# A change to a kernel

A Trainium2 kernel in Tile for eight cores. Each change is traced through the code before it is run; then its result is given, and at the end why.

## The inputs

From the reference program:

~~~python
kernel_name = 'mk_conv_seq_d2_conv_nchw128_84f03d'
~~~

The reference program's inputs, by name, type and shape, before any split over the cores:

~~~text
x: bfloat16 [4, 128, 64, 64]
L0_conv_norm_w: bfloat16 [128]
L0_conv_norm_b: bfloat16 [128]
L0_conv_qkv_w: bfloat16 [384, 128]
L0_conv_qkv_b: bfloat16 [384]
L0_conv_proj_w: bfloat16 [128, 128]
L0_conv_proj_b: bfloat16 [128]
L1_conv_w1: bfloat16 [128, 128, 3, 3]
L1_conv_alpha1: bfloat16 [1]
L1_conv_gamma1: bfloat16 [128]
L1_conv_beta1: bfloat16 [128]
L1_conv_w2: bfloat16 [128, 128, 3, 3]
L1_conv_alpha2: bfloat16 [1]
L1_conv_gamma2: bfloat16 [128]
L1_conv_beta2: bfloat16 [128]
~~~

## The kernel

This version passes the check below.

~~~python
import contextlib
import numpy as np
import concourse.bass as bass
from concourse import mybir
from concourse.kernels.custom_comms.operand import get_peer_info
from concourse.libnrt import PhysicalAddress, logical_to_physical_core_id
F32 = mybir.dt.float32
BF16 = mybir.dt.bfloat16
ACTF = mybir.ActivationFunctionType
ALU = mybir.AluOpType
NCHUNK = 4
CH = 512
NKB = 32
DV = 3072
EPS = 1e-5
SC = 32.0 ** -0.5
SAFE = 33.5
KIF = 22
GROUPS8 = [list(range(8))]
def input_shard_spec():
    return {"x": (("core_a", "core_b"), None, None, None)}
def _consts(nc):
    p = np.arange(128)
    ident = np.eye(128, dtype=np.float32)
    grp = (p[:, None] // 16 == p[None, :] // 16).astype(np.float32) / 16.0
    sel = np.zeros((128, 3), np.float32)
    for r in range(8):
        sel[2 * r, 0] = -0.125
        sel[2 * r + 1, 1] = 0.125
        sel[2 * r, 2] = 0.125
    head = (p[:, None] // 32 == np.arange(4)[None, :]).astype(np.float32)
    allc = np.concatenate([ident, grp, sel, head], axis=1)
    return nc.inline_tensor(allc, name="const_pack")
def kernel(tc, ins, outs):
    nc = tc.nc
    x = ins["x"]
    out = outs[0]
    V, S, T, G = nc.vector, nc.scalar, nc.tensor, nc.gpsimd
    const_d = _consts(nc)
    mk_d = nc.inline_tensor(np.tile(np.array([[0.0, 1.0], [1.0, 0.0]], np.float32)[:, None, :], (1, 128, 1)), name="mk_tab")
    pid = nc.sync.partition_id()
    half_sp = pid % 2
    with (
        tc.sbuf_pool(name="persist", bufs=1) as pp,
        tc.sbuf_pool(name="work", bufs=2) as wp,
        tc.sbuf_pool(name="pexp", bufs=5) as ep,
        tc.psum_pool(name="ps", bufs=1) as ps,
    ):
        PE, POOL = mybir.EngineType.PE, mybir.EngineType.Pool
        xt = pp.tile([128, 4096], BF16, name="xt")
        xo = pp.tile([128, 2048], BF16, name="xo")
        xf = x[0].rearrange("c h w -> c (h w)")
        cpk = pp.tile([128, 263], F32, name="cpk")
        wqkv = pp.tile([128, 3, 128], BF16, name="wqkv")
        wproj = pp.tile([128, 128], BF16, name="wproj")
        vr = pp.tile([16, 128], BF16, name="vr")
        alr = pp.tile([1, 2], BF16, name="alr")
        mk = pp.tile([128, 2], F32, name="mk")
        w1r = pp.tile([128, 1152], BF16, name="w1r")
        w2r = pp.tile([128, 1152], BF16, name="w2r")
        def row(r, ap, eng=nc.gpsimd):
            eng.dma_start(out=vr[r : r + 1, :], in_=ap.rearrange("(o c) -> o c", o=1))
        for i in range(4):
            nc.sync.dma_start(out=xt[:, i * 1024 : (i + 1) * 1024], in_=xf[:, i * 1024 : (i + 1) * 1024])
        nc.sync.dma_start(out=cpk[:], in_=const_d[:, :])
        nc.sync.dma_start(out=wqkv[:], in_=ins["L0_conv_qkv_w"].rearrange("(t o) c -> o t c", t=3))
        row(0, ins["L0_conv_norm_w"])
        row(1, ins["L0_conv_norm_b"])
        nc.gpsimd.dma_start(out=vr[2:5, :], in_=ins["L0_conv_qkv_b"].rearrange("(t c) -> t c", t=3))
        xs = x[0, :, bass.ds(half_sp * 32, 32), :].rearrange("c h w -> c (h w)")
        nc.sync.dma_start(out=xo[:], in_=xs)
        row(5, ins["L0_conv_proj_b"])
        row(6, ins["L1_conv_gamma1"])
        row(7, ins["L1_conv_beta1"])
        row(8, ins["L1_conv_gamma2"])
        row(9, ins["L1_conv_beta2"])
        nc.gpsimd.dma_start(out=alr[:, 0:1], in_=ins["L1_conv_alpha1"].rearrange("(a o) -> a o", o=1))
        nc.gpsimd.dma_start(out=alr[:, 1:2], in_=ins["L1_conv_alpha2"].rearrange("(a o) -> a o", o=1))
        nc.sync.dma_start(out=wproj[:], in_=ins["L0_conv_proj_w"][:, :])
        nc.sync.dma_start(out=w1r[:], in_=ins["L1_conv_w1"].rearrange("o i a b -> o (i a b)"))
        nc.sync.dma_start(out=w2r[:], in_=ins["L1_conv_w2"].rearrange("o i a b -> o (i a b)"))
        nc.sync.dma_start(out=mk[:], in_=mk_d[bass.ds(half_sp, 1), :, :].rearrange("a p f -> (a p) f"))
        pidv = nc.vector.partition_id()
        partner = (pidv // 2) * 2 + (1 - pidv % 2)
        identf = cpk[:, 0:128]
        grpf = cpk[:, 128:256]
        sel = cpk[0:16, 256:259]
        warm = pp.tile([1, 2], F32, name="warm")
        V.memset(warm[:], 0.0)
        S.preload_act_table_set("natural_log_exp_and_others")
        S.activation(out=warm[:, 1:2], in_=warm[:, 0:1], func=ACTF.Exp)
        ones = pp.tile([128, 32], BF16, name="ones")
        V.memset(ones[:], 1.0)
        onesr = pp.tile([1, 128], BF16, name="onesr")
        V.memset(onesr[:], 1.0)
        wdat = pp.tile([128, 512], BF16, name="wdat")
        V.memset(wdat[:], 0.0)
        grp_one = pp.tile([4, 1], F32, name="grp_one")
        V.memset(grp_one[:], 1.0)
        headb = pp.tile([128, 4], BF16, name="headb")
        ident = pp.tile([128, 128], BF16, name="ident")
        S.copy(out=ident[:], in_=identf)
        V.tensor_copy(out=headb[:], in_=cpk[:, 259:263])
        def psa(nm="sa"):
            return ps.tile([128, 2048], F32, name=nm, tag="sa")
        def psb(nm="sb"):
            return ps.tile([128, 1024], F32, name=nm, tag="sb")
        def misc(nm="misc"):
            return ps.tile([128, 512], F32, name=nm, tag="misc")
        st = pp.tile([128, 6, 6], F32, name="st")
        mea = pp.tile([128, 2], F32, name="mea")
        meb = pp.tile([128, 2], F32, name="meb")
        junk = pp.tile([128, 1024], BF16, name="junk")
        for i, s0 in enumerate((0, 512, 1024, 2560, 3072, 3584)):
            V.bn_stats(out=st[:, i, :], in_=xt[:, s0 : s0 + 512])
        S.activation(out=junk[:], in_=xt[:, 1536:2560], func=ACTF.Copy, scale=1.0 / 4096.0, accum_out=meb[:, 0:1])
        S.activation(out=junk[:], in_=xt[:, 1536:2560], func=ACTF.Square, scale=1.0 / 64.0, accum_out=meb[:, 1:2])
        V.bn_aggr(out=mea[:], in_=st[:].rearrange("p a b -> p (a b)"))
        V.scalar_tensor_tensor(out=mea[:, 1:2], in0=mea[:, 0:1], scalar=mea[:, 0:1], in1=mea[:, 1:2], op0=ALU.mult, op1=ALU.add)
        me = pp.tile([128, 2], F32, name="me")
        V.scalar_tensor_tensor(out=me[:], in0=mea[:], scalar=DV / 4096.0, in1=meb[:], op0=ALU.mult, op1=ALU.add)
        wU = pp.tile([128, 384], BF16, name="wU")
        wS = pp.tile([128, 384], BF16, name="wS")
        wpT = pp.tile([128, 128], BF16, name="wpT")
        vf = pp.tile([128, 10], F32, name="vf")
        alf = pp.tile([128, 2], F32, name="alf")
        kT = [pp.tile([128, 4096], BF16, name=f"kT{p}") for p in range(2)]
        qT = [pp.tile([128, 2048], BF16, name=f"qT{p}") for p in range(2)]
        va = pp.tile([128, NKB, 128], BF16, name="va")
        qbias = pp.tile([128, 1], F32, name="qbias")
        gs = pp.tile([128, 2], F32, name="gs")
        gBb = pp.tile([128, 1], BF16, name="gBb")
        xpad = pp.tile([128, 68, 66], BF16, name="xpad")
        h1 = pp.tile([128, 34, 66], BF16, name="h1")
        cw = [pp.tile([128, 9, 128], BF16, name=f"cw{j}") for j in range(2)]
        qbs = [pp.tile([128, 1152], BF16, name=f"wqb{j}") for j in range(2)]
        qfs = [pp.tile([128, 1152], F32, name=f"wq{j}") for j in range(2)]
        pb = pp.tile([128, 1], F32, name="pb")
        bnp = pp.tile([128, 2, 4], F32, name="bnp")
        bst = [pp.tile([128, 6, 6], F32, name=f"bst{j}") for j in range(2)]
        y1 = [pp.tile([128, 512], F32, name=f"y1_{j}") for j in range(3)]
        ye = pp.tile([128, 256], F32, name="ye")
        halo_s = pp.tile([128, 256], BF16, name="halo_s")
        halo_r = pp.tile([128, 8, 256], BF16, name="halo_r")
        pieces = ((0, 256), (256, 512), (512, 1024), (1024, 2048))
        gat = [pp.tile([128, 8, q1 - q0], BF16, name=f"gat{k}") for k, (q0, q1) in enumerate(pieces)]
        def rsqrt(dst, src):
            S.activation(out=dst, in_=src, func=ACTF.Ln)
            S.activation(out=dst, in_=dst, func=ACTF.Exp, scale=-0.5)
        region = contextlib.ExitStack()
        region.enter_context(tc.manual_schedule(engines={PE, POOL}))
        if True:
            def keep_warm(bank, n, w=512):
                for _ in range(n):
                    T.matmul(bank[:, 0:w], lhsT=wdat[:, 0:128], rhs=wdat[:, 0:w], start=True, stop=True)
            wb = psa("warmup")
            keep_warm(wb, 20)
            mt = ps.tile([128, 1024], BF16, name="mt", tag="misc")
            for t in range(3):
                T.transpose(mt[:, t * 128 : (t + 1) * 128], wqkv[:, t, :], ident[:])
            S.copy(out=wU[:], in_=mt[:, 0:384])
            mv5 = ps.tile([128, 1024], BF16, name="mv5", tag="sb")
            T.transpose(mv5[:, 0:5], vr[0:5, :], ident[0:5, 0:5])
            V.tensor_copy(out=vf[:, 0:5], in_=mv5[:, 0:5])
            gst = ps.tile([128, 512], F32, name="gst", tag="acc")
            T.matmul(gst[:, 0:2], lhsT=grpf, rhs=me[:], start=True, stop=True)
            keep_warm(wb, 7)
            V.tensor_copy(out=gs[:], in_=gst[:, 0:2])
            nvg = pp.tile([128, 6], F32, name="nvg")
            V.scalar_tensor_tensor(out=nvg[:, 0:1], in0=gs[:, 0:1], scalar=gs[:, 0:1], in1=gs[:, 1:2], op0=ALU.mult, op1=ALU.subtract)
            V.tensor_scalar(out=nvg[:, 1:2], in0=nvg[:, 0:1], scalar1=-1.0, scalar2=0.0, op0=ALU.mult, op1=ALU.max)
            V.tensor_scalar_add(out=nvg[:, 2:3], in0=nvg[:, 1:2], scalar1=EPS)
            rsqrt(nvg[:, 3:4], nvg[:, 2:3])
            V.tensor_scalar_mul(out=nvg[:, 4:5], in0=nvg[:, 3:4], scalar1=vf[:, 0:1])
            V.tensor_scalar_mul(out=wS[:, 128:256], in0=wU[:, 128:256], scalar1=nvg[:, 4:5])
            V.tensor_scalar_mul(out=wS[:, 0:128], in0=wU[:, 0:128], scalar1=nvg[:, 4:5])
            V.scalar_tensor_tensor(out=nvg[:, 0:1], in0=gs[:, 0:1], scalar=nvg[:, 4:5], in1=vf[:, 1:2], op0=ALU.mult, op1=ALU.subtract)
            V.tensor_scalar_mul(out=gBb[:], in0=nvg[:, 0:1], scalar1=-1.0)
            V.tensor_scalar_mul(out=wS[:, 256:384], in0=wU[:, 256:384], scalar1=nvg[:, 4:5])
            flat = [t_[:].rearrange("p a b -> p (a b)") for t_ in gat]
            sqk, pslow, ptr, sqq = flat[3][:, 0:4096], flat[3][:, 4096:8192], flat[2], flat[1]
            G.memset(xpad[:, 0:36, :], 0.0)
            G.memset(h1[:], 0.0)
            def even_odd(t_, i, o, n=2):
                return t_[:, i * 512 : (i + 1) * 512].rearrange("p (a o k) -> p a o k", a=2, o=2)[:, :, o, :]
            def square(dst, src, i):
                cols = slice(i * 512, (i + 1) * 512)
                G.tensor_mul(out=dst[:, cols], in0=src[:, cols], in1=src[:, cols])
            flag = pp.tile([1, 1], mybir.dt.int32, name="flag")
            def guard():
                m = misc()
                for b in range(48):
                    src = sqk[:, b * 128 : (b + 1) * 128] if b < 32 else sqq[:, (b - 32) * 128 : (b - 31) * 128]
                    T.matmul(m[:, 4 * b : 4 * b + 4], lhsT=src, rhs=headb[:], start=True, stop=True)
                    if b % 16 == 15:
                        yield
                mxn = pp.tile([128, 8], F32, name="mxn")
                V.tensor_reduce(out=mxn[:, 0:4], in_=m[:, 0:128].rearrange("p (b h) -> p h b", h=4), axis=mybir.AxisListType.X, op=ALU.max)
                V.tensor_reduce(out=mxn[:, 4:8], in_=m[:, 128:192].rearrange("p (b h) -> p h b", h=4), axis=mybir.AxisListType.X, op=ALU.max)
                yield "evac"
                m = misc()
                for j in range(2):
                    T.transpose(m[0:4, j * 128 : (j + 1) * 128], mxn[:, 4 * j : 4 * j + 4], identf)
                kq = pp.tile([4, 4], F32, name="kq")
                V.tensor_reduce(out=kq[:, 0:2], in_=m[0:4, 0:256].rearrange("p (j t) -> p j t", j=2), axis=mybir.AxisListType.X, op=ALU.max)
                V.tensor_mul(out=kq[:, 2:3], in0=kq[:, 0:1], in1=kq[:, 1:2])
                V.tensor_scalar(out=kq[:, 3:4], in0=kq[:, 2:3], scalar1=(SAFE / SC) ** 2, scalar2=0.0, op0=ALU.is_le, op1=ALU.add)
                yield "evac"
                m = misc()
                T.matmul(m[0:1, 0:1], lhsT=kq[:, 3:4], rhs=grp_one[:], start=True, stop=True)
                V.tensor_scalar(out=flag[:], in0=m[0:1, 0:1], scalar1=3.5, scalar2=0.0, op0=ALU.is_ge, op1=ALU.add)
                yield "evac"
            def make_k(i):
                m = misc()
                T.matmul(m[:], lhsT=wS[:, 128:256], rhs=xt[:, i * 512 : (i + 1) * 512], start=True, stop=True)
                V.tensor_copy(out=kT[0][:, i * 512 : (i + 1) * 512], in_=m[:])
                V.tensor_copy(out=even_odd(kT[1][64:128], i, 1), in_=even_odd(kT[0][0:64], i, 1))
                V.tensor_copy(out=even_odd(kT[1][0:64], i, 0), in_=even_odd(kT[0][64:128], i, 0))
                square(sqk, kT[0], i)
                yield
            def make_q(i, tile=None):
                m = misc() if tile is None else tile
                cols = slice(i * 512, (i + 1) * 512)
                T.matmul(m[:, 0:512], lhsT=wS[:, 0:128], rhs=xo[:, cols], start=True, stop=True)
                V.tensor_scalar_add(out=qT[0][:, cols], in0=m[:, 0:512], scalar1=qbias[:])
                V.tensor_copy(out=qT[1][64:128, cols], in_=qT[0][0:64, cols])
                V.tensor_copy(out=qT[1][0:64, cols], in_=qT[0][64:128, cols])
                square(sqq, qT[0], i)
                yield
            def make_v(i):
                m = misc()
                for j in range(4):
                    kb = 4 * i + j
                    T.matmul(m[:, j * 128 : (j + 1) * 128], lhsT=xt[:, kb * 128 : (kb + 1) * 128], rhs=wS[:, 256:384], start=True, stop=True)
                V.tensor_copy(out=va[:, 4 * i : 4 * i + 4, :], in_=m[:].rearrange("p (a b) -> p a b", a=4))
                yield
            def quant():
                m = misc()
                T.matmul(m[:, 0:2], lhsT=onesr[:], rhs=alr[:], start=True, stop=True)
                V.tensor_copy(out=alf[:], in_=m[:, 0:2])
                V.reciprocal(out=bnp[:, :, 0], in_=alf[:])
                neg = pp.tile([128, 2], F32, name="neg")
                V.tensor_scalar_mul(out=neg[:], in0=bnp[:, :, 0], scalar1=-1.0)
                V.tensor_max(out=neg[:], in0=neg[:], in1=bnp[:, :, 0])
                V.tensor_mul(out=bnp[:, :, 1], in0=neg[:], in1=alf[:])
                V.tensor_mul(out=neg[:], in0=neg[:], in1=neg[:])
                V.tensor_scalar_mul(out=bnp[:, :, 2], in0=neg[:], scalar1=64.0 * EPS)
                for j in range(2):
                    wr = (w1r, w2r)[j]
                    q = qfs[j]
                    E = G
                    E.tensor_scalar(out=q[:], in0=wr[:], scalar1=bnp[:, j, 0:1], scalar2=3.0, op0=ALU.mult, op1=ALU.min)
                    E.tensor_scalar(out=q[:], in0=q[:], scalar1=-4.0, scalar2=3072.0, op0=ALU.max, op1=ALU.add)
                    E.tensor_scalar(out=q[:], in0=q[:], scalar1=-3072.0, scalar2=12582912.0, op0=ALU.add, op1=ALU.add)
                    E.tensor_scalar(out=qbs[j][:], in0=q[:], scalar1=-12582912.0, scalar2=0.0, op0=ALU.add, op1=ALU.add)
                yield "evac"
            def params():
                m = ps.tile([128, 1024], BF16, name="mt", tag="misc")
                T.transpose(m[:, 0:128], wproj[:], ident[:])
                T.transpose(m[:, 128:138], vr[0:10, :], ident[0:10, 0:10])
                V.tensor_copy(out=wpT[:], in_=m[:, 0:128])
                V.tensor_copy(out=vf[:, 5:10], in_=m[:, 133:138])
                yield "evac"
                m = misc()
                T.matmul(m[:, 0:1], lhsT=wU[:, 256:384], rhs=gBb[:], start=True, stop=True)
                vb = pp.tile([128, 1], BF16, name="vb")
                V.tensor_add(out=vb[:], in0=m[:, 0:1], in1=vf[:, 4:5])
                yield "evac"
                m = misc()
                T.matmul(m[:, 0:1], lhsT=wpT[:], rhs=vb[:], start=True, stop=True)
                V.tensor_add(out=pb[:], in0=m[:, 0:1], in1=vf[:, 5:6])
                for j in range(2):
                    V.scalar_tensor_tensor(out=bnp[:, j, 3:4], in0=bnp[:, j, 1:2], scalar=8.0, in1=vf[:, 6 + 2 * j : 7 + 2 * j], op0=ALU.mult, op1=ALU.mult)
                yield
            def conv_tr(j, taps):
                m = ps.tile([128, 1024], BF16, name="mt", tag="misc")
                for n, t in enumerate(taps):
                    T.transpose(m[:, n * 128 : (n + 1) * 128], qbs[j][:].rearrange("p (i t) -> p i t", t=9)[:, :, t], ident[:])
                V.tensor_copy(out=cw[j][:, taps[0] : taps[-1] + 1, :], in_=m[:, 0 : len(taps) * 128].rearrange("p (a b) -> p a b", b=128))
                yield "evac" if len(taps) < 3 else None
            def conv_taps(dst, j, src, r0, nr):
                for t in range(9):
                    kh, kw = t // 3, t % 3
                    T.matmul(dst, lhsT=cw[j][:, t, :], rhs=src[:, r0 + kh : r0 + kh + nr, kw : kw + 64], start=(t == 0), stop=(t == 8))
                    yield
            def conv1_piece(c):
                r0, nr, k = {0: (1, 6, 0), 1: (7, 8, 1), 3: (25, 6, 2)}[c]
                m = misc()
                yield from conv_taps(m[:, 0 : nr * 64], 0, xpad, r0 + 1, nr)
                V.bn_stats(out=bst[0][:, k, :], in_=m[:, 0 : nr * 64])
                V.tensor_copy(out=y1[k][:, 0 : nr * 64], in_=m[:, 0 : nr * 64])
            def halo():
                G.tensor_copy(out=halo_s[:, 0:128].rearrange("p (a b) -> p a b", a=2), in_=xpad[:, 2:4, 1:65])
                G.tensor_copy(out=halo_s[:, 128:256].rearrange("p (a b) -> p a b", a=2), in_=xpad[:, 32:34, 1:65])
                with tc.collective(replica_groups=GROUPS8, shared_outs=[halo_r[:]], sems=1) as cc:
                    (recv,) = cc.sems
                    inc = cc.remote_dma_broadcast_einops(halo_r[:], halo_s[:], remote_sem=recv, repeat="R p f -> S p R f")
                    cc.wait_inc(recv, inc, acquire=[halo_r[:]])
                for r0, q0, k in ((0, 128, 0), (34, 0, 1)):
                    V.tensor_scalar_mul(
                        out=xpad[:, r0 : r0 + 2, 1:65],
                        in0=halo_r[:, bass.ds(partner, 1), q0 : q0 + 128].rearrange("p o (a b) -> p (o a) b", a=2),
                        scalar1=mk[:, k : k + 1],
                    )
                yield "evac"
            def edge_rows():
                m = misc()
                for t in range(9):
                    kh, kw = t // 3, t % 3
                    T.matmul(m[:, 0:256], lhsT=cw[0][:, t, :], rhs=xpad[:, kh : kh + 64, :].rearrange("p (e a) b -> p e a b", e=2)[:, :, 0:2, kw : kw + 64], start=(t == 0), stop=(t == 8))
                    yield
                V.bn_stats(out=bst[0][:, 3, :], in_=m[:, 64:192])
                V.tensor_copy(out=ye[:], in_=m[:, 0:256])
            def proj(c):
                m = misc()
                T.matmul(m[:], lhsT=wpT[:], rhs=atc[c][:], start=True, stop=True)
                resid(c, m[:], 0, 512)
                yield
            def resid(c, src, lo, n):
                r0 = 2 + 8 * c + lo // 64
                V.scalar_tensor_tensor(
                    out=xpad[:, r0 : r0 + n // 64, 1:65],
                    in0=src.rearrange("p (a b) -> p a b", b=64),
                    scalar=pb[:],
                    in1=xo[:, c * 512 + lo : c * 512 + lo + n].rearrange("p (a b) -> p a b", b=64),
                    op0=ALU.add,
                    op1=ALU.add,
                )
            sweeps = [(c, p) for c in (0, 3, 1, 2) for p in range(2)]
            units = [(s, kb) for s in range(8) for kb in range(NKB)]
            groups = []
            i = 0
            while i < len(units):
                n = 2 if len(groups) % 2 == 0 else 1
                groups.append(units[i : i + n])
                i += n
            NG = len(groups)
            s_t, p_t, acc, atc = {}, {}, {}, {}
            def emit_scores(g, n_fill=0, t=None):
                if t is None:
                    t = psa() if g % 2 == 0 else psb()
                keep_warm(t, n_fill, 384)
                s_t[g] = t
                for n, (s, kb) in enumerate(groups[g]):
                    c, p = sweeps[s]
                    for h in range(2):
                        r = 64 * (kb % 2) + 32 * h
                        T.matmul(
                            t[:, (2 * n + h) * CH : (2 * n + h + 1) * CH],
                            lhsT=kT[p ^ (kb % 2)][r : r + 32, kb * 128 : (kb + 1) * 128],
                            rhs=qT[p ^ (kb % 2)][r : r + 32, c * CH : (c + 1) * CH],
                            start=True,
                            stop=True,
                        )
            def emit_exp(g):
                n = len(groups[g])
                w = 2048 if g % 2 == 0 else 1024
                nm = "pa" if g % 2 == 0 else "pb"
                pt = ep.tile([128, w], BF16, name=nm, tag=nm)
                p_t[g] = pt
                S.activation(out=pt[:, 0 : n * 1024], in_=s_t.pop(g)[:, 0 : n * 1024], func=ACTF.Exp, scale=SC)
            def emit_pv(g, n):
                pt = p_t[g]
                s, kb = groups[g][n]
                c, p = sweeps[s]
                if s not in acc:
                    acc[s] = ps.tile([128, 512], F32, name="acc", tag="acc")
                a = acc[s]
                for h in range(2):
                    hh = 2 * p + h
                    rv = 64 * p + 32 * h
                    ro = 64 * (1 - p) + 32 * h
                    rhs = pt[:, (2 * n + h) * CH : (2 * n + h + 1) * CH]
                    T.matmul(a[rv : rv + 32, :], lhsT=va[:, kb, 32 * hh : 32 * hh + 32], rhs=rhs, start=(kb == 0), stop=(kb == NKB - 1), tile_position=(0, rv))
                    T.matmul(a[ro : ro + 32, :], lhsT=ones[:], rhs=rhs, start=(kb == 0), stop=(kb == NKB - 1), tile_position=(0, ro))
                if kb == NKB - 1 and s < 7:
                    finish_sweep(s)
            def finish_sweep(s):
                c, p = sweeps[s]
                a = acc.pop(s)
                cp = wp.tile([128, 512], F32, name="cp", tag="cp")
                V.tensor_copy(out=cp[:], in_=a[:])
                rec = wp.tile([128, 512], F32, name="rec", tag="rec")
                lo, hi = 64 * p, 64 * (1 - p)
                if p == 0:
                    atc[c] = wp.tile([128, 512], BF16, name="at", tag="at")
                V.reciprocal(out=rec[lo : lo + 64, :], in_=cp[hi : hi + 64, :])
                V.tensor_mul(out=atc[c][lo : lo + 64, :], in0=cp[lo : lo + 64, :], in1=rec[lo : lo + 64, :])
                if p == 1:
                    add_bg(now[0] + 3, proj(c))
                    add_bg(now[0] + 4, conv1_piece(c))
                    if c == 3:
                        add_bg(now[0] + 5, halo())
                        add_bg(now[0] + 15, edge_rows())
            later = []
            def add_bg(period, gen):
                later.append((period, gen))
                later.sort(key=lambda e: e[0])
            now = [0]
            m0, b0 = misc(), psb()
            qb2 = ps.tile([128, 512], F32, name="qb2", tag="acc")
            T.matmul(m0[:], lhsT=wS[:, 128:256], rhs=xt[:, 0:512], start=True, stop=True)
            T.matmul(b0[:, 0:512], lhsT=wS[:, 0:128], rhs=xo[:, 0:512], start=True, stop=True)
            T.matmul(b0[:, 512:513], lhsT=wU[:, 0:128], rhs=gBb[:], start=True, stop=True)
            T.matmul(qb2[:], lhsT=wS[:, 0:128], rhs=xo[:, 0:512], start=True, stop=True)
            V.tensor_add(out=qbias[:], in0=b0[:, 512:513], in1=vf[:, 2:3])
            S.copy(out=kT[0][:, 0:512], in_=m0[:])
            S.copy(out=even_odd(kT[1][64:128], 0, 1), in_=even_odd(m0[0:64], 0, 1))
            S.activation(out=qT[1][64:128, 0:512], in_=qb2[0:64, :], func=ACTF.Identity, bias=qbias[0:64])
            V.tensor_scalar_add(out=qT[0][:, 0:512], in0=b0[:, 0:512], scalar1=qbias[:])
            V.tensor_copy(out=qT[1][0:64, 0:512], in_=qT[0][64:128, 0:512])
            V.tensor_copy(out=even_odd(kT[1][0:64], 0, 0), in_=even_odd(kT[0][64:128], 0, 0))
            square(sqk, kT[0], 0)
            square(sqq, qT[0], 0)
            head_bg = []
            for i in range(1, 8):
                head_bg += [make_k(i), make_v(i - 1)]
            head_bg.append(make_v(7))
            add_bg(8, make_q(1))
            add_bg(9, make_q(2))
            add_bg(9, make_q(3))
            add_bg(10, quant())
            add_bg(11, guard())
            add_bg(12, params())
            for k, taps in enumerate(([0, 1, 2, 3], [4, 5, 6, 7], [8])):
                add_bg(22 + k, conv_tr(0, taps))
            for k, taps in enumerate(([0, 1, 2, 3], [4, 5, 6, 7], [8])):
                add_bg(45 + k, conv_tr(1, taps))
            cur = [None]
            def bg_step():
                if head_bg:
                    for _ in head_bg.pop(0):
                        pass
                    return 1
                if cur[0] is None and later and later[0][0] <= now[0]:
                    cur[0] = later.pop(0)[1]
                while cur[0] is not None:
                    r = next(cur[0], "end")
                    if r != "end":
                        return 0 if r == "evac" else 1
                    cur[0] = later.pop(0)[1] if later and later[0][0] <= now[0] else None
                return 0
            def fallback():
                AX = mybir.AxisListType.X
                fst = pp.tile([128, 8], F32, name="fst")
                ob = pp.tile([128, 128], BF16, name="ob")
                obT = pp.tile([128, 128], BF16, name="obT")
                qz = pp.tile([128, 128], BF16, name="qz")
                oacc = pp.tile([128, 128], F32, name="oacc")
                def half_scores(n):
                    t = psa("fs")
                    for j in range(4):
                        k0 = (4 * n + j) * 512
                        T.matmul(t[:, j * 512 : (j + 1) * 512], lhsT=qz[:], rhs=kT[0][:, k0 : k0 + 512], start=True, stop=True)
                    return t
                with tc.For_i(0, 16) as i:
                    qs = bass.ds(i * 128, 128)
                    V.memset(oacc[:], 0.0)
                    with tc.For_i(0, 4) as hh:
                        mask = cpk[:, bass.ds(hh + 259, 1)]
                        V.tensor_scalar_mul(out=qz[:], in0=qT[0][:, qs], scalar1=mask)
                        t = half_scores(0)
                        V.tensor_reduce(out=fst[:, 0:1], in_=t[:], axis=AX, op=ALU.max)
                        t = half_scores(1)
                        V.tensor_reduce(out=fst[:, 1:2], in_=t[:], axis=AX, op=ALU.max)
                        V.tensor_max(out=fst[:, 2:3], in0=fst[:, 0:1], in1=fst[:, 1:2])
                        V.tensor_scalar_mul(out=fst[:, 3:4], in0=fst[:, 2:3], scalar1=-SC)
                        S.activation(out=pslow[:, 2048:4096], in_=t[:], func=ACTF.Exp, scale=SC, bias=fst[:, 3:4], accum_out=fst[:, 4:5])
                        t = half_scores(0)
                        S.activation(out=pslow[:, 0:2048], in_=t[:], func=ACTF.Exp, scale=SC, bias=fst[:, 3:4], accum_out=fst[:, 5:6])
                        V.tensor_add(out=fst[:, 6:7], in0=fst[:, 4:5], in1=fst[:, 5:6])
                        V.reciprocal(out=fst[:, 7:8], in_=fst[:, 6:7])
                        for n in range(2):
                            u = ps.tile([128, 2048], BF16, name="ft", tag="sb")
                            for j in range(16):
                                kb = 16 * n + j
                                T.transpose(u[:, j * 128 : (j + 1) * 128], pslow[:, kb * 128 : (kb + 1) * 128], ident[:])
                            V.tensor_copy(out=ptr[:, n * 2048 : (n + 1) * 2048], in_=u[:])
                        m = misc("fo")
                        for kb in range(NKB):
                            T.matmul(m[:, 0:128], lhsT=ptr[:, kb * 128 : (kb + 1) * 128], rhs=va[:, kb, :], start=(kb == 0), stop=(kb == NKB - 1))
                        V.tensor_scalar_mul(out=ob[:], in0=m[:, 0:128], scalar1=fst[:, 7:8])
                        u = ps.tile([128, 2048], BF16, name="fu", tag="sb")
                        T.transpose(u[:, 0:128], ob[:], ident[:])
                        V.scalar_tensor_tensor(out=oacc[:], in0=u[:, 0:128], scalar=mask, in1=oacc[:], op0=ALU.mult, op1=ALU.add)
                    V.tensor_copy(out=obT[:], in_=oacc[:])
                    m = misc("fp")
                    T.matmul(m[:, 0:128], lhsT=wpT[:], rhs=obT[:], start=True, stop=True)
                    V.scalar_tensor_tensor(out=xo[:, qs], in0=m[:, 0:128], scalar=pb[:], in1=xo[:, qs], op0=ALU.add, op1=ALU.add)
                for t_ in [wpT, pb, qT[0], qT[1]] + list(atc.values()) + [p_t[g] for g in sorted({g for g, _ in pvq})]:
                    V.memset(t_[:], 0.0)
                for t_ in acc.values():
                    V.memset(t_[:], 1.0)
            pvq = []
            LAG = 2
            for k in range((NG + 1) // 2):
                now[0] = k
                if k == KIF - 1:
                    safe = nc.values_load(flag[0:1, 0:1], min_val=0, max_val=1)
                if k == KIF:
                    keep_warm(misc("fill"), 4)
                    region.close()
                    with tc.If(safe < 1):
                        fallback()
                    region.enter_context(tc.manual_schedule(engines={PE, POOL}))
                emit_scores(2 * k)
                emit_exp(2 * k)
                busy_pe = bool(head_bg)
                tb = None
                if busy_pe:
                    bg_step()
                    if k < 2:
                        tb = psb()
                        keep_warm(tb, 2 - k)
                n_pv = min(4, len(pvq) - LAG)
                n_bg, done_pv = None, 0
                for j in range(n_pv):
                    if j and groups[pvq[0][0]][pvq[0][1]][1] == 0:
                        break
                    emit_pv(*pvq.pop(0))
                    done_pv += 1
                    if j == 1:
                        if busy_pe:
                            emit_scores(2 * k + 1, 0, tb)
                            emit_exp(2 * k + 1)
                        n_bg = bg_step()
                if n_bg is None:
                    if busy_pe:
                        emit_scores(2 * k + 1, 0, tb)
                        emit_exp(2 * k + 1)
                    n_bg = bg_step()
                n_fill = 0 if busy_pe else max(0, 5 - done_pv - n_bg)
                pvq += [(2 * k, n) for n in range(len(groups[2 * k]))]
                if 2 * k + 1 < NG:
                    if not busy_pe:
                        emit_scores(2 * k + 1, n_fill)
                        emit_exp(2 * k + 1)
                    pvq += [(2 * k + 1, n) for n in range(len(groups[2 * k + 1]))]
            for e in pvq:
                emit_pv(*e)
            for gen in [cur[0]] + [e[1] for e in later]:
                for _ in gen or ():
                    pass
            c, p = sweeps[7]
            a = acc.pop(7)
            lo, hi = 64 * p, 64 * (1 - p)
            m = psb("plast")
            dmy = psa("dmy")
            keep_warm(dmy, 4)
            t1 = misc("t1")
            conv_t1 = conv_taps(t1[:, 0:256], 0, xpad, 16, 4)
            for n, (q0, w) in enumerate(((0, 256), (256, 256))):
                r_ = wp.tile([128, 512], F32, name="rec", tag="rec")[lo : lo + 64, q0 : q0 + w]
                S.activation(out=r_, in_=a[hi : hi + 64, q0 : q0 + w], func=ACTF.Ln)
                S.activation(out=r_, in_=r_, func=ACTF.Exp, scale=-1.0)
                V.tensor_mul(out=atc[c][lo : lo + 64, q0 : q0 + w], in0=a[lo : lo + 64, q0 : q0 + w], in1=r_)
                if n:
                    for _ in range(4):
                        next(conv_t1)
                T.matmul(m[:, 512 * n : 512 * n + w], lhsT=wpT[:], rhs=atc[c][:, q0 : q0 + w], start=True, stop=True)
                if n == 0:
                    keep_warm(dmy, 2)
                resid(c, m[:, 512 * n : 512 * n + w], q0, w)
            for _ in conv_t1:
                pass
            t2 = ps.tile([128, 512], F32, name="t2", tag="acc")
            for _ in conv_taps(t2[:, 0:384], 0, xpad, 20, 6):
                pass
            V.bn_stats(out=bst[0][:, 4, :], in_=t1[:, 0:256])
            V.bn_stats(out=bst[0][:, 5, :], in_=t2[:, 0:384])
            keep_warm(dmy, 3)
            def bn_exchange(j, npieces, bank):
                gamma, beta, eps = bnp[:, j, 3:4], vf[:, 7 + 2 * j : 8 + 2 * j], bnp[:, j, 2:3]
                bmv = pp.tile([128, 2], F32, name=f"bmv{j}")
                V.bn_aggr(out=bmv[:], in_=bst[j][:, 0:npieces, :].rearrange("p a b -> p (a b)"))
                V.scalar_tensor_tensor(out=bmv[:, 1:2], in0=bmv[:, 0:1], scalar=bmv[:, 0:1], in1=bmv[:, 1:2], op0=ALU.mult, op1=ALU.add)
                srecv = pp.tile([128, 8, 2], F32, name=f"srecv{j}")
                with tc.collective(replica_groups=GROUPS8, shared_outs=[srecv[:]], sems=1) as cc:
                    (recv,) = cc.sems
                    inc = cc.remote_dma_broadcast_einops(srecv[:], bmv[:], remote_sem=recv, repeat="R p f -> S p R f")
                    cc.wait_inc(recv, inc, acquire=[srecv[:]])
                if j == 0:
                    keep_warm(dmy, 14)
                g2 = pp.tile([128, 4], F32, name=f"g2_{j}")
                V.tensor_reduce(out=g2[:, 0:2], in_=srecv[:].rearrange("p r f -> p f r"), axis=mybir.AxisListType.X, op=ALU.add)
                V.tensor_mul(out=g2[:, 2:3], in0=g2[:, 0:1], in1=g2[:, 0:1])
                nv = pp.tile([128, 6], F32, name=f"nv{j}")
                V.scalar_tensor_tensor(out=nv[:, 0:1], in0=g2[:, 1:2], scalar=8.0, in1=g2[:, 2:3], op0=ALU.mult, op1=ALU.subtract)
                V.tensor_scalar(out=nv[:, 1:2], in0=nv[:, 0:1], scalar1=0.0, scalar2=eps, op0=ALU.max, op1=ALU.add)
                rsqrt(nv[:, 3:4], nv[:, 1:2])
                V.tensor_scalar(out=nv[:, 2:3], in0=g2[:, 0:1], scalar1=gamma, scalar2=-0.125, op0=ALU.mult, op1=ALU.mult)
                V.tensor_scalar_mul(out=nv[:, 4:5], in0=nv[:, 3:4], scalar1=gamma)
                E = V if j == 0 else G
                E.tensor_scalar(out=nv[:, 5:6], in0=nv[:, 2:3], scalar1=nv[:, 3:4], scalar2=beta, op0=ALU.mult, op1=ALU.add)
                return nv
            nv = bn_exchange(0, 6, psb("bnx0"))
            A1, B1 = nv[:, 4:5], nv[:, 5:6]
            abm = pp.tile([128, 4], F32, name="abm")
            def rows3(ap):
                return ap.rearrange("p (a b) -> p a b", b=64)
            def h_act(r, src, k=None):
                sc, bi = (A1, B1) if k is None else (abm[:, 2 * k : 2 * k + 1], abm[:, 2 * k + 1 : 2 * k + 2])
                n = src.shape[-1] // 64
                S.activation(out=h1[:, r : r + n, 1:65], in_=rows3(src), func=ACTF.Relu, scale=sc, bias=bi)
            def h_dve(r, src):
                w = src.shape[-1]
                z = wp.tile([128, 512], BF16, name="hz", tag="hz")[:, 0:w]
                V.tensor_scalar(out=z, in0=src, scalar1=A1, scalar2=B1, op0=ALU.mult, op1=ALU.add)
                V.tensor_scalar_max(out=h1[:, r : r + w // 64, 1:65], in0=rows3(z), scalar1=0.0)
            h_act(8, y1[1][:, 0:256])
            h_act(12, y1[1][:, 256:384])
            h_dve(14, y1[1][:, 384:512])
            h_dve(20, t2[:, 0:384])
            h_act(16, t1[:, 0:256])
            h_act(26, y1[2][:, 0:384])
            V.tensor_scalar_mul(out=abm[:, 0:2], in0=nv[:, 4:6], scalar1=mk[:, 0:1])
            V.tensor_scalar_mul(out=abm[:, 2:4], in0=nv[:, 4:6], scalar1=mk[:, 1:2])
            S.activation(out=h1[:, 1:33:31, 1:65], in_=rows3(ye[:, 64:192]), func=ACTF.Relu, scale=A1, bias=B1)
            h_act(33, ye[:, 192:256], 1)
            h_act(0, ye[:, 0:64], 0)
            h_dve(2, y1[0][:, 0:384])
            c2b = psb("c2b")
            b2 = {1: c2b[:, 0:512]}
            n_st = 0
            for r0, nr in ((8, 4), (12, 4)):
                for _ in conv_taps(b2[1][:, (r0 - 8) * 64 : (r0 - 8 + nr) * 64], 1, h1, r0, nr):
                    pass
            V.bn_stats(out=bst[1][:, 0, :], in_=b2[1])
            for i, t_ in ((2, misc("c2c")), (3, ps.tile([128, 512], F32, name="c2d", tag="acc"))):
                b2[i] = t_[:]
                for _ in conv_taps(b2[i], 1, h1, 8 * i, 8):
                    pass
                V.bn_stats(out=bst[1][:, i - 1, :], in_=b2[i])
            c2s = psa("c2s")
            b2[0] = (c2s[:, 0:256], c2b[:, 512:768])
            for n in range(2):
                for _ in conv_taps(b2[0][n], 1, h1, 4 * n, 4):
                    pass
                V.bn_stats(out=bst[1][:, 3 + n, :], in_=b2[0][n])
            nv = bn_exchange(1, 5, c2s[:, 512:1024])
            A2, B2 = nv[:, 4:5], nv[:, 5:6]
            fin = [pp.tile([128, q1 - q0], BF16, name=f"fin{k}") for k, (q0, q1) in enumerate(pieces)]
            spare = [wp.tile([128, 512], F32, name="ftmp", tag="ftmp") for _ in range(2)] + y1
            for src, q0, w, k in ((b2[0][0], 0, 256, 0), (b2[0][1], 256, 256, 1), (b2[1], 512, 512, 2), (b2[2], 1024, 512, 3), (b2[3], 1536, 512, 3)):
                tmp = spare.pop(0)
                r0 = 2 + q0 // 64
                V.scalar_tensor_tensor(out=rows3(tmp[:, 0:w]), in0=rows3(src), scalar=A2, in1=xpad[:, r0 : r0 + w // 64, 1:65], op0=ALU.mult, op1=ALU.add)
                f0 = q0 - pieces[k][0]
                S.activation(out=fin[k][:, f0 : f0 + w], in_=tmp[:, 0:w], func=ACTF.Relu, bias=B2)
            region.close()
            region.enter_context(tc.manual_schedule(engines={PE, POOL, mybir.EngineType.SP}))
            of = out.rearrange("b c (h r) w -> c b h (r w)", h=2)
            for k, (q0, q1) in enumerate(pieces):
                nc.sync.dma_start(out=of[:, 0, 0, q0:q1], in_=fin[k][:])
            with tc.collective(replica_groups=GROUPS8, shared_outs=[g_[:] for g_ in gat], sems=4) as cc:
                sems = cc.sems
                for arm in tc.SwitchCoreId([POOL, mybir.EngineType.SP], n=128):
                    rank = arm.logical % 8
                    base = arm.logical - rank
                    def peer(r):
                        return PhysicalAddress.from_phys(logical_to_physical_core_id(base + r, arm.node_id_4), node_id=arm.node_id_4)
                    if rank == 0:
                        cc.wait_entry_barrier(synchronizes=[g_[:] for g_ in gat])
                        for k, (q0, q1) in enumerate(pieces):
                            total = sum(bin(get_peer_info(peer(r), arm.pa).peer_dma_mask).count("1") for r in range(1, 8))
                            cc.wait_inc(sems[k], total, acquire=[gat[k][:]])
                            if q1 - q0 < 512:
                                nc.sync.dma_start(out=of[:, 0:4, 1, q0:q1], in_=gat[k][:, 1:8:2, :])
                                nc.sync.dma_start(out=of[:, 1:4, 0, q0:q1], in_=gat[k][:, 2:8:2, :])
                                continue
                            for r in range(1, 8):
                                nc.sync.dma_start(out=of[:, r // 2, r % 2, q0:q1], in_=gat[k][:, r, :])
                    else:
                        info = get_peer_info(arm.pa, peer(0))
                        for k in range(4):
                            cc.remote_dma(gat[k][:, rank, :], fin[k][:], remote_sem=sems[k], pid=info.peer_pid, routing_id=info.peer_routing_id, dma_engine_mask=info.peer_dma_mask)
        region.close()
~~~

## The check

Each version is built for the chip and then run in the instruction-level simulator with its race detector on. The run must end, and the outputs must be finite and agree with the reference within bounds. A version can fail by a data race, a semaphore race, a deadlock, NaN or inf, wrong values, a read of memory that it has not written, or a refusal by the build. The simulator fills memory that was never written with NaN and refuses most reads of bytes that still belong to an earlier tile. Tile gives a tile its slot at its first write; tiles of one tag take their slots in the order in which the code first writes them, while other ready work may be reordered; a deadlock over slots is found when the kernel is built.

## Change 1, to the kernel above

~~~diff
--- before.py
+++ after.py
@@ -142,7 +142,7 @@
         ye = pp.tile([128, 256], F32, name="ye")
         halo_s = pp.tile([128, 256], BF16, name="halo_s")
         halo_r = pp.tile([128, 8, 256], BF16, name="halo_r")
-        pieces = ((0, 256), (256, 512), (512, 1024), (1024, 2048))
+        pieces = ((0, 256), (256, 512), (512, 1024), (1024, 1536), (1536, 2048))
         gat = [pp.tile([128, 8, q1 - q0], BF16, name=f"gat{k}") for k, (q0, q1) in enumerate(pieces)]
         def rsqrt(dst, src):
             S.activation(out=dst, in_=src, func=ACTF.Ln)
@@ -178,7 +178,7 @@
             V.tensor_scalar_mul(out=gBb[:], in0=nvg[:, 0:1], scalar1=-1.0)
             V.tensor_scalar_mul(out=wS[:, 256:384], in0=wU[:, 256:384], scalar1=nvg[:, 4:5])
             flat = [t_[:].rearrange("p a b -> p (a b)") for t_ in gat]
-            sqk, pslow, ptr, sqq = flat[3][:, 0:4096], flat[3][:, 4096:8192], flat[2], flat[1]
+            sqk, pslow, ptr, sqq = flat[4], flat[3], flat[2], flat[1]
             G.memset(xpad[:, 0:36, :], 0.0)
             G.memset(h1[:], 0.0)
             def even_odd(t_, i, o, n=2):
@@ -641,7 +641,7 @@
             A2, B2 = nv[:, 4:5], nv[:, 5:6]
             fin = [pp.tile([128, q1 - q0], BF16, name=f"fin{k}") for k, (q0, q1) in enumerate(pieces)]
             spare = [wp.tile([128, 512], F32, name="ftmp", tag="ftmp") for _ in range(2)] + y1
-            for src, q0, w, k in ((b2[0][0], 0, 256, 0), (b2[0][1], 256, 256, 1), (b2[1], 512, 512, 2), (b2[2], 1024, 512, 3), (b2[3], 1536, 512, 3)):
+            for src, q0, w, k in ((b2[0][0], 0, 256, 0), (b2[0][1], 256, 256, 1), (b2[1], 512, 512, 2), (b2[2], 1024, 512, 3), (b2[3], 1536, 512, 4)):
                 tmp = spare.pop(0)
                 r0 = 2 + q0 // 64
                 V.scalar_tensor_tensor(out=rows3(tmp[:, 0:w]), in0=rows3(src), scalar=A2, in1=xpad[:, r0 : r0 + w // 64, 1:65], op0=ALU.mult, op1=ALU.add)
@@ -652,7 +652,7 @@
             of = out.rearrange("b c (h r) w -> c b h (r w)", h=2)
             for k, (q0, q1) in enumerate(pieces):
                 nc.sync.dma_start(out=of[:, 0, 0, q0:q1], in_=fin[k][:])
-            with tc.collective(replica_groups=GROUPS8, shared_outs=[g_[:] for g_ in gat], sems=4) as cc:
+            with tc.collective(replica_groups=GROUPS8, shared_outs=[g_[:] for g_ in gat], sems=5) as cc:
                 sems = cc.sems
                 for arm in tc.SwitchCoreId([POOL, mybir.EngineType.SP], n=128):
                     rank = arm.logical % 8
@@ -664,14 +664,10 @@
                         for k, (q0, q1) in enumerate(pieces):
                             total = sum(bin(get_peer_info(peer(r), arm.pa).peer_dma_mask).count("1") for r in range(1, 8))
                             cc.wait_inc(sems[k], total, acquire=[gat[k][:]])
-                            if q1 - q0 < 512:
-                                nc.sync.dma_start(out=of[:, 0:4, 1, q0:q1], in_=gat[k][:, 1:8:2, :])
-                                nc.sync.dma_start(out=of[:, 1:4, 0, q0:q1], in_=gat[k][:, 2:8:2, :])
-                                continue
-                            for r in range(1, 8):
-                                nc.sync.dma_start(out=of[:, r // 2, r % 2, q0:q1], in_=gat[k][:, r, :])
+                            nc.sync.dma_start(out=of[:, 0:4, 1, q0:q1], in_=gat[k][:, 1:8:2, :])
+                            nc.sync.dma_start(out=of[:, 1:4, 0, q0:q1], in_=gat[k][:, 2:8:2, :])
                     else:
                         info = get_peer_info(arm.pa, peer(0))
-                        for k in range(4):
+                        for k in range(len(pieces)):
                             cc.remote_dma(gat[k][:, rank, :], fin[k][:], remote_sem=sems[k], pid=info.peer_pid, routing_id=info.peer_routing_id, dma_engine_mask=info.peer_dma_mask)
         region.close()
~~~

### Trace

1. The diff, hunk by hunk.
 - `pieces` gains a fifth entry: (1024, 2048) becomes (1024, 1536) and (1536, 2048). It drives `gat` and, later, `fin`.
 - The scratch aliases are now whole tiles: `sqk` on gat4, `pslow` on gat3, `ptr` on gat2, `sqq` on gat1.
 - The final loop sends the `b2[3]` chunk to k=4 instead of k=3.
 - The last collective asks for `sems=5`.
 - The rank 0 arm uses two strided DMAs per piece for every width, and the seven per-rank DMAs go.
 - The senders loop over `range(len(pieces))`.

2. Shapes and space. Widths are 256, 256, 512, 512, 512. Each `gat[k]` is `[128, 8, w]` BF16, so 4096, 4096, 8192, 8192 and 8192 bytes per partition, 32768 in total. Before it was 4096 + 4096 + 8192 + 16384 = 32768. The `fin` tiles hold 512 + 512 + 1024 + 1024 + 1024 = 4096 bytes, as 512 + 512 + 1024 + 2048 did. SBUF use does not grow. The names `gat4` and `fin4` come from the index, so each has its own tag in `pp`.

3. Do the aliases have enough columns?
 - `sqk`: `square(sqk, kT[0], i)` for i=0 writes 0:512, i=4 writes 2048:2560, i=7 writes 3584:4096. flat[4] has 8·512 = 4096 columns. `guard` reads b=31 at 3968:4096. It fits exactly.
 - `sqq`: i=0 to 3 end at 2048, and flat[1] has 2048. This is unchanged.
 - `pslow`: the fallback writes 2048:4096 and 0:2048, and its transposes read up to kb=31, 3968:4096. flat[3] has 4096.
 - `ptr`: unchanged at 4096.
 The bare `flat[4]` is already an AP made by `rearrange`, and the sliced form before it was one too, so `sqk[:, cols]` and its uses as operands stay legal.

4. gat3 used to get its slot from the early `square` writes. Its first write in program order is now `S.activation(out=pslow[:, 2048:4096], ...)` inside `tc.If(safe < 1)` and two `For_i` loops. Could a first write in a branch break allocation, or leave unwritten bytes for a later reader? Within the loop body, both halves of `pslow` are written before the transposes read any of it, the low half by the second activation. After the branch nothing reads the scratch contents. The next write is the remote data. gat2 as `ptr` likewise gets its first write in that branch, as do `fst` and `qz`. With bufs=1 and a tag of its own, gat3 waits for no other tile's release.

5. Ordering between scratch use and remote arrival. Pool writes gat4 in `square`, PE reads it in `guard`, and both finish their emission by k=21, since `flag` is loaded at `KIF - 1`. A peer's write into rank 0's gat4 comes much later. The collective lists `shared_outs=[g_[:] for g_ in gat]`, and rank 0 runs `cc.wait_entry_barrier(synchronizes=[g_[:] for g_ in gat])`. Both comprehensions run over all five tiles, so gat4 is covered without an edit.

6. The final loop, run by hand.
 - q0=0, k=0: f0=0, w=256, filling fin0.
 - q0=256, k=1: f0=0, filling fin1.
 - q0=512, k=2: f0=0, w=512, filling fin2.
 - q0=1024, k=3: f0 = 1024 − 1024 = 0, filling the 512 columns of fin3.
 - q0=1536, k=4: f0 = 1536 − 1536 = 0, filling fin4.
 Every column of every `fin` is written once. `spare` still holds two `ftmp` tiles and three `y1` tiles for five pops. Rank 0's own copy `of[:, 0, 0, q0:q1]` runs over five disjoint ranges.

7. Semaphores. Senders 1 to 7 each issue one `remote_dma` per k in 0..4, raising `sems[0]` to `sems[4]`. Rank 0 waits once on each for `total`, the sum over r=1..7 of the popcount of `peer_dma_mask`. That sum depends on the engine masks and not on piece size, so it is right for the narrower pieces as well. Could a sender's k=3 increments satisfy the k=4 wait? No: `sems[3]` and `sems[4]` are distinct objects. Did any literal 4 survive? The sender loop uses `len(pieces)` and the allocation is 5, so index 4 exists. The Trainium skill gives 256 semaphores per core. How the collective reserves its own share is not printed.

8. The gathered stores. For r = 1, 3, 5, 7 the old destinations were (b, h) = (0,1), (1,1), (2,1), (3,1). The source `gat[k][:, 1:8:2, :]` is `[128, 4, w]` and the destination `of[:, 0:4, 1, q0:q1]` is `[128, 4, w]` in the same order. For r = 2, 4, 6 they were (1,0), (2,0), (3,0). The source `2:8:2` gives 3 rows, and `of[:, 1:4, 0, ...]` gives 3. Slot 0, which no peer writes, is not read. Together with the local copy, all eight halves are stored, with no overlap.

9. Are the wide forms legal DMAs? The SBUF side keeps partitions in dim 0, and the later step is 2·512 elements within the partition's row of 4096, ending at slot 7 (3584:4096). The last dim is a contiguous run of 1024 bytes. A DMA has 128·4 = 512 data runs, 32 per engine over 16 engines, far below the 65,535 limit in the Trainium skill's DMA page. Dtypes are those of the old per-rank stores.

10. Removed instructions. The seven DMAs for the wide pieces carried no wait of their own. `cc.wait_inc(sems[k], total, acquire=[gat[k][:]])` stays ahead of both stores on each trip, so completion of all senders is waited for before the reads. SP issues 10 stores in the rank 0 arm, where it issued 2 + 2 + 7 + 7 = 18. Each Pool sender arm gains one remote DMA from fin4. Its producer is the ScalarE Relu into fin4, a dependency of the same form as for fin2.

11. Weighing. Splits, indices, sem count, sender trips and store shapes agree everywhere. The riskiest new access is the peers' write into gat4, formerly Pool and PE scratch. The line that closes it is the collective's `shared_outs=[g_[:] for g_ in gat]`, with `cc.wait_inc` on `sems[4]` before the reads. A small doubt stays on gat3's first write inside the branch and on the fifth collective semaphore. The forecast is that the version passes.

Verdict before the run: it passes the check (chance of passing: 91 in 100).

### Result

The version passed the check.

## Why change 1 passed

A near version deadlocked:

~~~text
concourse.bass_interp.DeadlockException: Deadlock detected!
 Core 0 deadlocked waiting for Sem97 (barrier_Pool_Activation_PE_DVE_SP_release), sem=0 is_ge 1 in instruction I-8771
 Core 0 deadlocked waiting for Sem97 (barrier_Pool_Activation_PE_DVE_SP_release), sem=0 is_ge 1 in instruction I-8773
~~~

From that version to this one:

~~~diff
--- before.py
+++ after.py
@@ -669,5 +669,5 @@
                     else:
                         info = get_peer_info(arm.pa, peer(0))
-                        for k in range(4):
+                        for k in range(len(pieces)):
                             cc.remote_dma(gat[k][:, rank, :], fin[k][:], remote_sem=sems[k], pid=info.peer_pid, routing_id=info.peer_routing_id, dma_engine_mask=info.peer_dma_mask)
         region.close()
~~~

Five pieces need five semaphores, five waits and five sends per peer. The place most easily missed was the sender loop, where the old literal stood. With `for k in range(len(pieces))`, ranks 1 to 7 also execute `cc.remote_dma(gat[k][:, rank, :], fin[k][:], remote_sem=sems[k], ...)` at k=4, so `sems[4]` on core 0 reaches the announced `total`. `sems=5` makes that index exist.

The near version kept `range(4)` while rank 0 still walked all five pieces. `cc.wait_inc(sems[k], total, acquire=[gat[k][:]])` itself holds no engine. It makes core 0's later reads of `gat[4]`, the two SP stores, wait for a count that no peer sends, and every announced count is also awaited at the kernel's end.

The message names only core 0, the only core that announces the fifth count. Its instructions I-8771 and I-8773 wait for `barrier_Pool_Activation_PE_DVE_SP_release` at 0. Likely they belong to engines already at a barrier that SP never joined; the message names neither SP nor `sems[4]`.

The other new risk, peers writing `gat[4]` after its use as `sqk`, is covered by `shared_outs=[g_[:] for g_ in gat]`, which follows the list.

On a chip. No chip run of this version is shown, and a pass in the simulator leaves that open.

The trace in hindsight. The forecast was right. Step 7 decided it: it matched five waits with five sends per peer and asked whether a literal 4 survived, which is the exact fault of the near version. 

Recounted: 32768 bytes of `gat` and 4096 of `fin` before and after, 4096 columns for `sqk` and `pslow`, five pops of `spare`, 10 stores against 18, 512 runs giving 32 per engine.

The separate slot per list entry (step 2), the first write of gat3 inside `tc.If` (step 4) and the reservation of the fifth semaphore (step 7) rested on lines not printed. The pass settles all three for the build and the simulator. Whether the fallback branch was taken in the run is not shown.

To carry over. When a gathered transfer is split into more pieces, check that the semaphore count, the receiver's announced waits and the sender's trip count all follow the new number. One piece announced but never sent leaves its reader waiting for ever.
